# A change to a kernel

A Trainium2 kernel in Tile for eight cores. Each change is traced through the code before it is run; then its result is given, and at the end why.

## The inputs

From the reference program:

~~~python
kernel_name = 'mk_adaln_d1_jaxref_r8_c58ec4'
~~~

The reference program's inputs, by name, type and shape, before any split over the cores:

~~~text
L0_attn_x: bfloat16 [8, 512, 128]
L0_attn_wq: bfloat16 [1024, 128]
L0_attn_wk: bfloat16 [1024, 128]
L0_attn_wv: bfloat16 [1024, 128]
L0_attn_wo: bfloat16 [128, 1024]
L0_ffn_g_shared: bfloat16 [128]
L0_ffn_W1_s: bfloat16 [2, 128, 512]
L0_ffn_b1_s: bfloat16 [2, 512]
L0_ffn_W2_s: bfloat16 [2, 512, 128]
L0_ffn_b2_s: bfloat16 [2, 128]
L0_ffn_g_routed: bfloat16 [128]
L0_ffn_W1_r: bfloat16 [8, 128, 512]
L0_ffn_b1_r: bfloat16 [8, 512]
L0_ffn_W2_r: bfloat16 [8, 512, 128]
L0_ffn_b2_r: bfloat16 [8, 128]
L0_ffn_centroids: bfloat16 [128, 8]
L0_c: bfloat16 [8, 128]
L0_wmod: bfloat16 [128, 768]
~~~

## The kernel

This version passes the check below.

~~~python
from contextlib import ExitStack
from concourse import mybir, bass
import concourse.tile as tile
from concourse.masks import make_identity
from concourse.replica_groups import CoreAddress, get_dma_mask_from_physical, logical_to_physical_core_id
AF = mybir.ActivationFunctionType
ALU = mybir.AluOpType
BF = mybir.dt.bfloat16
F32 = mybir.dt.float32
ET = mybir.EngineType
SHIFT = -40.0
PSUM = bass.MemoryType.PSUM
def input_shard_spec():
    b = ("core_a", "core_b", "hbm")
    return {"L0_attn_x": (b, None, None), "L0_c": (b, None)}
def bc(ap, shape):
    return ap.broadcast_to(shape)
def kernel(tc, ins, outs):
    nc = tc.nc
    out = outs[0]
    V, A, G, T = nc.vector, nc.scalar, nc.gpsimd, nc.tensor
    with ExitStack() as es:
        cp = es.enter_context(tc.tile_pool(name="const", bufs=1))
        wp = es.enter_context(tc.tile_pool(name="work", bufs=2))
        es.enter_context(tc.manual_schedule(engines={ET.PE, ET.Activation, ET.DVE, ET.Pool}))
        xin = ins["L0_attn_x"]
        X0 = cp.tile([128, 128], BF, name="X0")
        X1 = cp.tile([128, 3, 128], BF, name="X1")
        col = cp.tile([128, 3], BF, name="col")
        W3 = [cp.tile([128, 8, 128], BF, name=f"W{i}") for i in range(3)]
        wmA = cp.tile([128, 256], BF, name="wmA")
        wmB = cp.tile([128, 512], BF, name="wmB")
        wo = cp.tile([128, 1024], BF, name="wo")
        b1t = cp.tile([10, 512], BF, name="b1t")
        b2 = cp.tile([10, 128], BF, name="b2")
        cen = cp.tile([128, 8], BF, name="cen")
        W1 = cp.tile([128, 10, 512], BF, name="W1")
        W2 = cp.tile([128, 10, 4, 128], BF, name="W2")
        def xg(g):
            return X0[:] if g == 0 else X1[:, g - 1, :]
        def qkv(i, k):
            return dict(out=W3[i][:], in_=ins[k].rearrange("(b p) c -> p b c" if i == 2 else "(p b) c -> p b c", b=8))
        nc.sync.dma_start(out=X0[:], in_=xin[0].rearrange("(h q p) c -> q h p c", h=2, q=4)[0])
        nc.scalar.dma_start(out=col[:, 0:1], in_=ins["L0_c"].rearrange("a c -> c a"))
        G.dma_start(out=wmA[:], in_=ins["L0_wmod"][:, 0:256])
        nc.sync.dma_start(**qkv(0, "L0_attn_wq"))
        nc.sync.dma_start(**qkv(1, "L0_attn_wk"))
        nc.sync.dma_start(**qkv(2, "L0_attn_wv"))
        for hf in range(2):
            nc.sync.dma_start(out=X1[64 * hf:64 * hf + 64], in_=xin[0, 256 * hf + 64:256 * hf + 256, :].rearrange("(g p) c -> p g c", p=64))
        nc.sync.dma_start(out=wmB[:], in_=ins["L0_wmod"][:, 256:768])
        nc.sync.dma_start(out=wo[:], in_=ins["L0_attn_wo"][:, :])
        nc.sync.dma_start(out=col[:, 1:2], in_=ins["L0_ffn_g_shared"][:].rearrange("(c a) -> c a", a=1))
        nc.sync.dma_start(out=col[:, 2:3], in_=ins["L0_ffn_g_routed"][:].rearrange("(c a) -> c a", a=1))
        nc.sync.dma_start(out=cen[:], in_=ins["L0_ffn_centroids"][:, :])
        nc.sync.dma_start(out=b1t[0:2, :], in_=ins["L0_ffn_b1_s"][:, :])
        nc.sync.dma_start(out=b1t[2:10, :], in_=ins["L0_ffn_b1_r"][:, :])
        nc.sync.dma_start(out=W1[:, 0:2], in_=ins["L0_ffn_W1_s"].rearrange("e c h -> c e h"))
        nc.sync.dma_start(out=W1[:, 2:10], in_=ins["L0_ffn_W1_r"].rearrange("e c h -> c e h"))
        nc.sync.dma_start(out=W2[:, 0:2], in_=ins["L0_ffn_W2_s"].rearrange("e (p k) c -> p e k c", k=4))
        nc.sync.dma_start(out=W2[:, 2:10], in_=ins["L0_ffn_W2_r"].rearrange("e (p k) c -> p e k c", k=4))
        nc.sync.dma_start(out=b2[0:8, :], in_=ins["L0_ffn_b2_r"][:, :])
        nc.sync.dma_start(out=b2[8:10, :], in_=ins["L0_ffn_b2_s"][:, :])
        b1k = cp.tile([128, 3, 128], BF, name="b1k")
        G.memset(b1k[:], 0.0)
        nc.sync.dma_start(out=b1k[0:4, 0, :], in_=ins["L0_ffn_b1_s"][0].rearrange("(p k) -> k p", k=4))
        for e in range(2):
            nc.sync.dma_start(out=b1k[0:4, e + 1, :], in_=ins["L0_ffn_b1_r"][e].rearrange("(p k) -> k p", k=4))
        A.preload_act_table_set("natural_log_exp_and_others")
        warm = cp.tile([128, 512], BF, name="warm")
        V.memset(warm[:], 0.0)
        idf = cp.tile([128, 128], F32, name="idf")
        make_identity(nc, idf[:])
        idb = cp.tile([128, 128], BF, name="idb")
        G.tensor_copy(idb[:], idf[:])
        mhalf = cp.tile([128, 3, 1], F32, name="mhalf")
        G.memset(mhalf[:], -0.5)
        ebase = cp.tile([128, 8], F32, name="ebase")
        G.memset(ebase[:], 2.718281828459045)
        hT, QT, KT, VA, OT = [], [], [], [], []
        for g in range(4):
            hT.append(cp.tile([128, 128], BF, name=f"hT{g}"))
            QT.append(cp.tile([128, 2, 16, 32], BF, name=f"QT{g}"))
            KT.append(cp.tile([128, 2, 16, 32], BF, name=f"KT{g}"))
            VA.append(cp.tile([128, 2, 2, 4, 65], BF, name=f"VA{g}"))
            OT.append(cp.tile([128, 8, 128], BF, name=f"OT{g}"))
            G.memset(VA[g][:, :, :, :, 64:65], 1.0)
        WT = [cp.tile([128, 1024], BF, name=f"WT{i}") for i in range(3)]
        WoT = cp.tile([128, 8, 128], BF, name="WoT")
        mrow = cp.tile([128, 4, 128], F32, name="mrow")
        gbb = cp.tile([128, 128], BF, name="gbb")
        saca = cp.tile([128, 2], F32, name="saca")
        b1T = cp.tile([128, 4, 10], F32, name="b1T")
        cenf = cp.tile([128, 8], F32, name="cenf")
        Rall = cp.tile([128, 8, 2, 4, 1], F32, name="Rall")
        xT = cp.tile([128, 512], BF, name="xT")
        lg = cp.tile([128, 4, 8], F32, name="lg")
        pw = cp.tile([128, 4, 8], F32, name="pw")
        nl = cp.tile([128, 4, 8], F32, name="nl")
        bounce = nc.dram_tensor("bounce", [512, 128], F32)
        base4 = cp.tile([128, 4, 128], F32, name="base4")
        bs4 = cp.tile([128, 4, 128], F32, name="bs4")
        psI = tc.tile_pool(name="psI", bufs=1, space=PSUM)
        pi_ = psI.__enter__()
        bk = [pi_.tile([128, 512], F32, name=f"bk{i}") for i in range(8)]
        def mt(shape, dt, name):
            return pm_.tile(shape, dt, tag="m", name=name)
        def small(name, n=1):
            return wp.tile([128, n], F32, tag=name, name=name)
        def rstd_pool(var, eps, tag):
            e, r = small(tag + "e"), small(tag + "r")
            G.tensor_scalar(e[:], var, eps, None, op0=ALU.add)
            G.tensor_tensor(r[:], e[:], mhalf[:, 0], op=ALU.pow)
            return r
        def rstd_act(var, eps, tag):
            e, r = small(tag + "e"), small(tag + "r")
            A.activation(e[:], var, AF.Ln, bias=eps)
            A.activation(r[:], e[:], AF.Exp, scale=-0.5)
            return r
        def stats(x, mv):
            st = small("bs6", 6)
            V.bn_stats(st[:], x)
            V.bn_aggr(mv, st[:])
        def ln1_t(g, xn):
            pt = mt([128, 128], BF, "pt")
            T.transpose(pt[:], xn[:], idb[:])
            return pt
        def ln1_b(g, pt):
            V.tensor_scalar(hT[g][:], pt[:], saca[:, 1:2], saca[:, 0:1], op0=ALU.mult, op1=ALU.add)
        def wtr(i, pa, pb):
            for b in range(8):
                T.transpose((pa if b < 5 else pb)[:, 128 * (b % 5):128 * (b % 5) + 128], W3[i][:, b, :], idb[:])
        def wev(i, pa, pb):
            for cp_, p, lo, n in ((V.tensor_copy, pa, 0, 5), (A.copy, pb, 5, 3)):
                cp_(WT[i][:].rearrange("h (c b q) -> h b c q", b=8, c=16)[:, lo:lo + n], p[:, 0:128 * n].rearrange("h (b c q) -> h b c q", b=n, c=16))
        def qkm(g, i, half, pq):
            for c in range(8):
                pos = 4 * (c % 2) + c // 2
                for hf in range(2):
                    T.matmul(pq[64 * hf:64 * hf + 64, 64 * pos:64 * pos + 64], lhsT=WT[i][:, 64 * (8 * half + c):64 * (8 * half + c) + 64],
                             rhs=hT[g][:, 64 * hf:64 * hf + 64], start=True, stop=True)
        def qkc(g, i, half, pq, copy, pp=slice(0, 2), lo=0, hi=8):
            copy((QT, KT)[i][g][:, pp, 8 * half + lo:8 * half + hi, :], pq[:].rearrange("p (c q t) -> p q c t", c=8, q=2)[:, pp, lo:hi, :])
        def qk(g, i, half, copy):
            pq = mt([128, 512], F32, "pq")
            qkm(g, i, half, pq)
            qkc(g, i, half, pq, copy)
        def vproj(g, hf, copy):
            wv = WT[2][:].rearrange("p (i j r) -> p i j r", i=2, j=4)
            pv = mt([128, 512], F32, "pv")
            for pp in range(2):
                for j in range(4):
                    T.matmul(pv[32 * j:32 * j + 32, 256 * pp:256 * pp + 256], lhsT=hT[g][:, 64 * hf + 32 * pp:64 * hf + 32 * pp + 32],
                             rhs=wv[:, :, j, :], start=True, stop=True, tile_position=(0, 32 * j))
            copy(VA[g][:, hf, :, :, 0:64], pv[:].rearrange("p (a b d) -> p a b d", a=2, b=4))
        VS = {}
        def vfull(g, hf, copy):
            if hf == 0:
                VS[g] = wp.tile([128, 16, 65], BF, tag="VS", name="VS")
                G.memset(VS[g][:, :, 64:65], 1.0)
            if hf < 2:
                pv = mt([128, 512], F32, "pv")
                T.matmul(pv[:], lhsT=hT[g][:], rhs=WT[2][:, 512 * hf:512 * hf + 512], start=True, stop=True)
                copy(VS[g][:].rearrange("p (j k) d -> p j k d", j=4)[:, :, 2 * hf:2 * hf + 2, 0:64], pv[:].rearrange("p (j r d) -> p j r d", j=4, r=2))
            if hf == 2:
                vb = nc.dram_tensor(f"vb{g}", [128, 1040], BF)
                nc.sync.dma_start(out=vb[:, :], in_=VS[g][:].rearrange("p c d -> p (c d)"))
                for h in range(4):
                    nc.sync.dma_start(out=VA[g][:, h // 2, h % 2, :, :].rearrange("p k d -> p (k d)"),
                                      in_=vb[32 * h:32 * h + 32, :].rearrange("t (j x) -> j t x", j=4))
        St, Pt, Ot = {}, {}, {}
        def S_(n):
            q, jb = n // 4, n % 4
            g, pp = q // 2, q % 2
            S = St[n] = ps_.tile([128, 2, 512], F32, tag="s", name="S")
            for hd in range(2):
                T.matmul(S[:, hd, :], lhsT=KT[g][64 * hd:64 * hd + 64, pp, 4 * jb:4 * jb + 4, :],
                         rhs=QT[g][64 * hd:64 * hd + 64, pp, :, :], start=True, stop=True)
        def E_(n):
            P = Pt[n] = wp.tile([128, 2, 512], BF, tag="P", name="P", bufs=6)
            A.activation(P[:], St.pop(n)[:], AF.Exp, scale=0.125, bias=SHIFT)
        def AV_(n):
            q, jb = n // 4, n % 4
            g, pp = q // 2, q % 2
            if jb == 0:
                Ot[q] = po_.tile([128, 2, 512], F32, tag="o", name="O")
            P = Pt.pop(n)
            O = Ot[q][:, :, 0:260].rearrange("p h (b d) -> p h b d", b=4)
            if n > 26 and jb < 3:
                T.matmul(Ot[q][:, 0, 260:512], lhsT=idb[:], rhs=warm[:, 0:252], start=(jb == 0), stop=False, skip_group_check=True)
            for hd in range(2):
                for ib in range(4):
                    T.matmul(O[:, hd, ib, :], lhsT=P[:, hd, 128 * ib:128 * ib + 128], rhs=VA[g][:, hd, pp, jb, :],
                             start=(jb == 0 and ib == 0 and not (n > 26 and hd == 0)), stop=(jb == 3 and ib == 3), skip_group_check=True)
            if jb == 3:
                norm(q)
        Ons = {}
        def norm(q):
            O = Ot.pop(q)[:, :, 0:260].rearrange("p h (b d) -> p h b d", b=4)
            V.reciprocal(Rall[:, q], O[:, :, :, 64:65])
            On = Ons[q] = wp.tile([128, 2, 4, 64], BF, tag="On", name="On", bufs=4)
            V.tensor_mul(On[:], O[:, :, :, 0:64], bc(Rall[:, q], [128, 2, 4, 64]))
        def otr(q):
            g, pp = q // 2, q % 2
            pT = mt([128, 2, 2, 128], BF, "pT")
            for hd in range(2):
                for i2 in range(2):
                    T.transpose(pT[:, hd, i2, :], Ons[q][:, hd, 2 * i2:2 * i2 + 2, :], idb[:])
            dst = OT[g][:].rearrange("p k (h q t) -> p h k q t", h=2, q=2)[:, :, :, pp, :]
            V.tensor_copy(dst, pT[:].rearrange("p h i (c t) -> p h (i c) t", c=4))
        st = [dict() for _ in range(4)]
        def post1(g):
            py = st[g]["py"] = mt([128, 128], F32, "py")
            T.matmul(py[:], lhsT=idb[:], rhs=xg(g), start=True, stop=False)
            for k in range(8):
                T.matmul(py[:], lhsT=OT[g][:, k, :], rhs=WoT[:, k, :], start=False, stop=(k == 7))
        def post2(g):
            py = st[g]["py"]
            mv = small("mv", 2)
            stats(py[:], mv[:])
            x1 = st[g]["x1"] = wp.tile([128, 128], F32, tag="x1", name="x1")
            V.tensor_copy(x1[:], py[:])
            r = rstd_pool(mv[:, 1:2], 1e-5, "b")
            u = st[g]["u"] = wp.tile([128, 128], F32, tag="u", name="u")
            G.tensor_scalar(u[:], x1[:], mv[:, 0:1], r[:], op0=ALU.subtract, op1=ALU.mult)
            G.tensor_mul(u[:], u[:], mrow[:, 2, :])
            G.tensor_add(u[:], u[:], mrow[:, 1, :])
        def msq(u, eps=0.0):
            junk = wp.tile([128, 128], F32, tag="junk", name="junk")
            ms = small("ms")
            V.tensor_tensor_reduce(junk[:], u[:], u[:], 1.0 / 128, eps, op0=ALU.mult, op1=ALU.add, accum_out=ms[:])
            return ms
        def post3(g):
            u = st[g]["u"]
            r2 = rstd_pool(msq(u)[:], 1.1920929e-07, "c")
            ur = st[g]["ur"] = wp.tile([128, 128], BF, tag="ur", name="ur")
            G.tensor_scalar(ur[:], u[:], r2[:], None, op0=ALU.mult)
        def post4(g, copy=V.tensor_copy):
            pt = mt([128, 128], BF, "ptu")
            T.transpose(pt[:], st[g]["ur"][:], idb[:])
            copy(xT[:].rearrange("c (h q t) -> c h q t", h=2, q=4)[:, :, g, :], pt[:].rearrange("c (h t) -> c h t", h=2))
        def post5(g):
            u, x1 = st[g]["u"], st[g]["x1"]
            pu = mt([128, 128], F32, "pu")
            T.transpose(pu[:], u[:], idf[:])
            uT = st[g]["uT"] = wp.tile([128, 128], F32, tag="uT", name="uT")
            V.tensor_copy(uT[:], pu[:])
            if g < 3:
                base(g)
        def post45(g):
            p = mt([128, 256], F32, "p45")
            pt, pu = p[:, 0:64].bitcast(BF), p[:, 128:256]
            T.transpose(pt, st[g]["ur"][:], idb[:])
            T.transpose(pu, st[g]["u"][:], idf[:])
            uT = st[g]["uT"] = wp.tile([128, 128], F32, tag="uT", name="uT")
            V.tensor_copy(xT[:].rearrange("c (h q t) -> c h q t", h=2, q=4)[:, :, g, :], pt.rearrange("c (h t) -> c h t", h=2))
            V.tensor_copy(uT[:], pu)
            base(g)
        def base(g):
            u, x1 = st[g]["u"], st[g]["x1"]
            G.tensor_mul(bs4[:, g], u[:], mrow[:, 3, :])
            G.tensor_add(bs4[:, g], bs4[:, g], x1[:])
        def rebase():
            for hf in range(2):
                nc.sync.dma_start(out=bounce[256 * hf:256 * hf + 256, :].rearrange("(q t) c -> t q c", q=4), in_=bs4[64 * hf:64 * hf + 64])
            nc.sync.dma_start(out=base4[:], in_=bounce[:, :].rearrange("(p t) c -> p t c", t=4))
        def post6(g):
            pl = mt([128, 8], F32, "pl")
            T.matmul(pl[:], lhsT=st[g]["uT"][:], rhs=cenf[:], start=True, stop=True)
            V.tensor_copy(lg[:, g, :], pl[:])
            V.tensor_scalar(nl[:, g, :], lg[:, g, :], -1.0, 87.0, op0=ALU.mult, op1=ALU.min)
            if g == 0:
                later.append(lambda: A.activation(pw[:, 0, :], nl[:, 0, :], AF.Exp))
        def pwr(g):
            G.tensor_tensor(pw[:, g, :], ebase[:], nl[:, g, :], op=ALU.pow)
        def chain1(g):
            py = st[g]["py"]
            mv = small("mv", 2)
            stats(py[:], mv[:])
            r = rstd_pool(mv[:, 1:2], 1e-5, "b")
            tt = wp.tile([128, 128], F32, tag="tt", name="tt")
            V.scalar_tensor_tensor(tt[:], in0=py[:], scalar=mv[:, 0:1], in1=mrow[:, 2, :], op0=ALU.subtract, op1=ALU.mult)
            x1 = st[g]["x1"] = wp.tile([128, 128], F32, tag="x1", name="x1")
            V.tensor_copy(x1[:], py[:])
            st[g]["tt"], st[g]["r"] = tt, r
        def chain2(g):
            u = st[g]["u"] = wp.tile([128, 128], F32, tag="u", name="u")
            V.scalar_tensor_tensor(u[:], in0=st[g]["tt"][:], scalar=st[g]["r"][:], in1=mrow[:, 1, :], op0=ALU.mult, op1=ALU.add)
            r2 = st[g]["r2"] = small("cr")
            G.tensor_tensor(r2[:], msq(u, 1.1920929e-07)[:], mhalf[:, 0], op=ALU.pow)
        def chain3(g):
            ur = st[g]["ur"] = wp.tile([128, 128], BF, tag="ur", name="ur")
            V.tensor_scalar(ur[:], st[g]["u"][:], st[g]["r2"][:], None, op0=ALU.mult)
        def warmup(k, n=512):
            for _ in range(k):
                T.matmul(bk[7][:, 0:n], lhsT=warm[:, 0:128], rhs=warm[:, 0:n], start=True, stop=True)
        warmup(7)
        mv0 = cp.tile([128, 2], F32, name="mv0")
        stats(X0[:], mv0[:])
        r0 = rstd_act(mv0[:, 1:2], 1e-5, "a")
        cf = small("cf")
        sl = small("sl")
        shl = cp.tile([128, 2], BF, name="shl")
        V.tensor_scalar(cf[:], col[:, 0:1], -87.0, None, op0=ALU.max)
        A.activation(sl[:], cf[:], AF.Exp, scale=-1.0)
        xn0 = wp.tile([128, 128], BF, tag="xn0", name="xn0")
        V.tensor_scalar(xn0[:], X0[:], mv0[:, 0:1], r0[:], op0=ALU.subtract, op1=ALU.mult)
        V.tensor_scalar(sl[:], sl[:], 1.0, None, op0=ALU.add)
        V.reciprocal(sl[:], sl[:])
        V.tensor_scalar(cf[:], col[:, 0:1], 1.0, None, op0=ALU.mult)
        V.tensor_scalar(shl[:, 0:1], sl[:], cf[:], None, op0=ALU.mult)
        V.scalar_tensor_tensor(shl[:, 1:2], in0=sl[:], scalar=cf[:], in1=shl[:, 0:1], op0=ALU.mult, op1=ALU.subtract)
        pt0 = bk[0][:].bitcast(BF)
        T.transpose(pt0[:, 0:128], xn0[:], idb[:])
        pm = bk[1]
        pwb = [bk[i][:].bitcast(BF) for i in range(2, 6)]
        wtr(0, pwb[0], pwb[1])
        for k in range(2):
            for q in range(2):
                T.matmul(pm[:, k:k + 1], lhsT=wmA[:, 128 * k:128 * k + 128], rhs=shl[:, q:q + 1], start=(q == 0), stop=(q == 1))
        wev(0, pwb[0], pwb[1])
        V.tensor_copy(saca[:, 0:1], pm[:, 0:1])
        V.tensor_scalar(saca[:, 1:2], pm[:, 1:2], 1.0, None, op0=ALU.add)
        V.tensor_scalar(hT[0][:], pt0[:, 0:128], saca[:, 1:2], saca[:, 0:1], op0=ALU.mult, op1=ALU.add)
        wtr(1, pwb[2], pwb[3])
        qkm(0, 0, 0, bk[6])
        qkm(0, 0, 1, bk[7])
        wev(1, pwb[2], pwb[3])
        qkc(0, 0, 0, bk[6], V.tensor_copy, slice(0, 1))
        qkc(0, 0, 1, bk[7], A.copy, slice(0, 1))
        qkm(0, 1, 0, bk[0])
        qkm(0, 1, 1, bk[1])
        qkc(0, 1, 0, bk[0], V.tensor_copy, slice(0, 1), 0, 4)
        qkc(0, 1, 0, bk[0], V.tensor_copy, slice(0, 1), 4, 8)
        qkc(0, 0, 1, bk[7], A.copy, slice(1, 2))
        qkc(0, 0, 0, bk[6], A.copy, slice(1, 2))
        qkc(0, 1, 1, bk[1], V.tensor_copy, slice(0, 1))
        qkc(0, 1, 0, bk[0], V.tensor_copy, slice(1, 2))
        qkc(0, 1, 1, bk[1], V.tensor_copy, slice(1, 2))
        psI.__exit__(None, None, None)
        pm_ = es.enter_context(tc.tile_pool(name="psM", bufs=2, space=PSUM, reuse_waits="tile"))
        psO = tc.tile_pool(name="psO", bufs=1, space=PSUM, reuse_waits="tile", side="right")
        po_ = psO.__enter__()
        psS = tc.tile_pool(name="psS", bufs=2, space=PSUM, reuse_waits="tile")
        ps_ = psS.__enter__()
        def wvt():
            p2 = mt([128, 1024], BF, "pw2")
            for b in range(8):
                T.transpose(p2[:, 128 * b:128 * b + 128], W3[2][:, b, :], idb[:])
            V.tensor_copy(WT[2][:], p2[:])
        S_(0)
        E_(0)
        S_(1)
        bg = {n: [] for n in range(33)}
        mvs = cp.tile([128, 3, 2], F32, name="mvs")
        r13 = cp.tile([128, 3, 1], F32, name="r13")
        xns = [cp.tile([128, 128], BF, name=f"xn{g}") for g in range(1, 4)]
        def ln1_next(gs, E):
            for g in gs:
                stats(X1[:, g, :], mvs[:, g, :])
            r = r13[:, gs[0]:gs[-1] + 1]
            G.tensor_scalar(r, mvs[:, gs[0]:gs[-1] + 1, 1:2], 1e-5, None, op0=ALU.add)
            G.tensor_tensor(r, r, mhalf[:, 0:len(gs)], op=ALU.pow)
            return lambda: [E.tensor_scalar(xns[g][:], X1[:, g, :], mvs[:, g, 0:1], r13[:, g], op0=ALU.subtract, op1=ALU.mult) for g in gs]
        def late_const():
            prow = mt([128, 512], F32, "prow")
            for q in range(2):
                T.matmul(prow[:], lhsT=bc(shl[:, q:q + 1], [128, 128]), rhs=wmB[:], start=(q == 0), stop=(q == 1))
            return prow
        def late_sign():
            for k in (0, 3):
                m = mrow[:, k, :]
                ge = wp.tile([128, 128], F32, tag="ge", name="ge")
                lt = wp.tile([128, 128], F32, tag="lt", name="lt")
                hi = wp.tile([128, 128], F32, tag="hi", name="hi")
                lo = wp.tile([128, 128], F32, tag="lo", name="lo")
                G.tensor_scalar(ge[:], m, 0.0, None, op0=ALU.is_ge)
                G.tensor_scalar(lt[:], m, 0.0, None, op0=ALU.is_lt)
                G.tensor_scalar(hi[:], m, 0.25, None, op0=ALU.max)
                G.tensor_scalar(lo[:], m, -0.25, None, op0=ALU.min)
                G.tensor_mul(ge[:], ge[:], hi[:])
                G.tensor_mul(lt[:], lt[:], lo[:])
                G.tensor_add(m, ge[:], lt[:])
            G.tensor_scalar(mrow[:, 2, :], mrow[:, 2, :], 1.0, None, op0=ALU.add)
            G.tensor_copy(gbb[:], mrow[:, 3, :])
        def late_b1():
            p = mt([128, 4, 10], BF, "pb1")
            for k in range(4):
                T.transpose(p[:, k, :], b1t[:].rearrange("e (p k) -> e k p", k=4)[:, k, :], idb[0:10, 0:10])
            V.tensor_copy(b1T[:], p[:])
            G.tensor_copy(cenf[:], cen[:])
        def w1s(e0, e1):
            V.tensor_scalar(W1[:, e0:e1], W1[:, e0:e1], col[:, 1 + (e0 >= 2):2 + (e0 >= 2)], None, op0=ALU.mult)
        def w2s(e):
            V.tensor_mul(W2[:, e], W2[:, e], bc(gbb[:].rearrange("p (a c) -> p a c", a=1), [128, 4, 128]))
        def w2p(e):
            G.tensor_mul(W2[:, e], W2[:, e], bc(gbb[:].rearrange("p (a c) -> p a c", a=1), [128, 4, 128]))
        def b2s():
            G.tensor_mul(b2[:], b2[:], gbb[0:10, :])
        def add(n, f, *a):
            bg[n].append(lambda: f(*a))
        def hTn(g):
            ln1_b(g, ln1_t(g, xns[g - 1]))
        def ga_wo(h):
            p = mt([128, 512], BF, "pwo")
            for k in range(4):
                T.transpose(p[:, 128 * k:128 * k + 128], wo[:, 512 * h + 128 * k:512 * h + 128 * k + 128], idb[:])
            V.tensor_mul(WoT[:, 4 * h:4 * h + 4], p[:].rearrange("p (k c) -> p k c", k=4), bc(mrow[:, 0:1, :], [128, 4, 128]))
        C = V.tensor_copy
        later = []
        def D(dst, src):
            later.append(lambda: A.copy(dst, src))
        ctx = {}
        add(0, lambda: ctx.__setitem__("x1", ln1_next([0], V)))
        add(0, wvt)
        add(1, vproj, 0, 0, D)
        add(1, lambda: ctx["x1"]())
        add(2, vproj, 0, 1, C)
        add(2, hTn, 1)
        add(3, lambda: D(mrow[:], late_const()[:].rearrange("p (k c) -> p k c", k=4)))
        add(3, lambda: ln1_next([1, 2], G)())
        add(4, qk, 1, 0, 0, C)
        add(4, qk, 1, 0, 1, D)
        add(5, late_sign)
        add(5, qk, 1, 1, 0, C)
        add(6, qk, 1, 1, 1, D)
        add(6, vproj, 1, 0, C)
        add(8, hTn, 2)
        add(8, vproj, 1, 1, D)
        add(9, qk, 2, 0, 0, D)
        add(9, qk, 2, 0, 1, C)
        add(11, ga_wo, 0)
        add(12, vfull, 2, 0, C)
        add(12, vfull, 2, 1, D)
        add(13, qk, 2, 1, 0, D)
        add(13, qk, 2, 1, 1, C)
        add(13, vfull, 2, 2, None)
        add(14, hTn, 3)
        add(15, ga_wo, 1)
        add(15, late_b1)
        add(16, vfull, 3, 0, D)
        add(17, vfull, 3, 1, C)
        add(18, vfull, 3, 2, None)
        add(18, w1s, 0, 1)
        add(19, qk, 3, 0, 0, C)
        add(19, w1s, 2, 3)
        add(20, qk, 3, 0, 1, D)
        add(21, qk, 3, 1, 0, C)
        add(22, w1s, 3, 4)
        add(23, qk, 3, 1, 1, C)
        for q in range(7):
            bg[4 * q + 6 - (q == 5) + (q == 6) + (q == 0)].insert(0, lambda q=q: otr(q))
        for g, t in enumerate(((17, 18, 20, 21, 23, 27), (24, 25, 26, 27, 28, None), (26, 27, 28, 29, None, None))):
            add(t[0], post1, g)
            bg[t[1]].insert(0, lambda g=g: chain1(g))
            add(t[2], chain2, g)
            add(t[3], chain3, g)
            if t[4]:
                bg[t[4]].insert(len(bg[t[4]]) * (g == 0), lambda g=g: post45(g))
            if t[5]:
                add(t[5], post6, g)
        add(19, b2s)
        add(15, w2p, 0)
        add(16, w2p, 2)
        add(19, w2p, 3)
        add(22, w2p, 4)
        add(25, w1s, 4, 5)
        avs = {3: [0], 4: [1], 5: [2, 3], 6: [], 7: [4, 5], 8: [6, 7]}
        for q in range(2, 8):
            avs[4 * q + 1] = []
            avs[4 * q + 2] = [4 * q, 4 * q + 1]
        avs[30], avs[31] = [28, 29, 30], []
        for n in range(7, 32):
            avs.setdefault(n, [n - 1])
        for n in range(32):
            if n + 1 < 32 and n > 0:
                S_(n + 1)
            if n > 0:
                E_(n)
            for f in later:
                f()
            later.clear()
            if n == 30:
                post6(1)
            for k in avs.get(n, []):
                AV_(k)
            for f in bg[n]:
                f()
        psS.__exit__(None, None, None)
        psH = es.enter_context(tc.tile_pool(name="psH", bufs=3, space=PSUM, reuse_waits="tile"))
        psX = es.enter_context(tc.tile_pool(name="psX", bufs=1, space=PSUM, reuse_waits="tile"))
        acc = cp.tile([128, 4, 128], F32, name="acc")
        G4 = cp.tile([128, 4, 10], F32, name="G4")
        gT = cp.tile([10, 512], F32, name="gT")
        gTb = cp.tile([10, 512], BF, name="gTb")
        GTs, Ys = {}, {}
        ORD = [0, 2, 3, 4, 5, 6, 7, 8, 9, 1]
        def up(i, lo=0, hi=256, rep=1):
            e, hb = ORD[i // 4], i % 4
            if i not in GTs:
                GTs[i] = wp.tile([128, 512], BF, tag="gl", name="gl", bufs=8)[:]
            n = hi - lo
            H = psH.tile([128, 2, n], F32, tag="h", name="H")
            for _ in range(rep):
                T.matmul(H[:], lhsT=W1[:, e, :].rearrange("c (p k) -> c k p", k=4)[:, hb, :],
                         rhs=xT[:].rearrange("c (h t) -> c h t", h=2)[:, :, lo:hi], start=True, stop=True)
            if n == 192:
                A.activation(GTs[i][:, 0:384].rearrange("p (q h t) -> p h q t", q=3, h=2), H[:].rearrange("p h (q t) -> p h q t", q=3), AF.Gelu, bias=b1T[:, hb, e:e + 1])
            else:
                A.activation(GTs[i].rearrange("p (h t) -> p h t", h=2)[:, :, lo:hi], H[:], AF.Gelu, bias=b1T[:, hb, e:e + 1])
        Ht, Yh = {}, {}
        def last_bias(k):
            H = Ht[k] = psH.tile([128, 4, 2, 64], F32, tag="h", name="H")
            T.matmul(H[:].rearrange("c k h t -> c k (h t)"), lhsT=b1k[:, k, :], rhs=bc(idb[:, 0:4].rearrange("p (k a) -> p k a", a=1), [128, 4, 128]),
                     start=True, stop=False, skip_group_check=True)
        def last_up(k):
            H = Ht[k]
            for hb in range(4):
                T.matmul(H[:, hb], lhsT=W1[:, ORD[k], :].rearrange("c (p k) -> c k p", k=4)[:, hb, :],
                         rhs=xT[:].rearrange("c (h t) -> c h t", h=2)[:, :, 192:256], start=False, stop=(hb == 3), skip_group_check=True)
            A.activation(G0[k][:, :, 384:512].rearrange("p k (h t) -> p k h t", h=2), H[:], AF.Gelu)
        def down_g(i, gs):
            k, hb = i // 4, i % 4
            if k not in Yh:
                Yh[k] = psX.tile([128, 4, 128], F32, name="Yx") if k == 2 else psY.tile([128, 4, 128], F32, tag="y", name="Y")
            for g in gs:
                T.matmul(Yh[k][:, g, :], lhsT=G0[k][:, hb, 128 * g:128 * g + 128], rhs=W2[:, ORD[k], hb, :],
                         start=(hb == 0 and g == 0), stop=(hb == 3 and g == 3), skip_group_check=True)
        def combine_g(k, gt):
            if k == 0:
                V.tensor_add(bs4[:], bs4[:], Yh[0][:])
                return
            for g in range(4):
                V.scalar_tensor_tensor(bs4[:, g], in0=Yh[k][:, g, :], scalar=gt[:, g, ORD[k] - 2:ORD[k] - 1], in1=bs4[:, g], op0=ALU.mult, op1=ALU.add)
        def down(i):
            k, hb = i // 4, i % 4
            e = ORD[k]
            if hb == 0:
                Ys[k] = mt([128, 4, 128], F32, "Ym") if k == 3 else psY.tile([128, 4, 128], F32, tag="y", name="Y")
            for t in range(4):
                T.matmul(Ys[k][:, t, :], lhsT=GTs[i].rearrange("h (p t) -> h t p", t=4)[:, t, :], rhs=W2[:, e, hb, :],
                         start=(hb == 0 and t == 0), stop=(hb == 3 and t == 3), skip_group_check=True)
        def router():
            sc = wp.tile([128, 4, 8], F32, tag="sc", name="sc")
            m8 = wp.tile([128, 4, 8], F32, tag="m8", name="m8")
            mk = wp.tile([128, 4, 8], F32, tag="mk", name="mk")
            sm = wp.tile([128, 4, 1], F32, tag="sm", name="sm")
            gt = wp.tile([128, 4, 10], F32, tag="gt", name="gt")
            V.memset(gt[:, :, 8:10], 1.0)
            for g in range(4):
                V.max(m8[:, g, :], lg[:, g, :])
            V.tensor_tensor(mk[:], lg[:], bc(m8[:, :, 1:2], [128, 4, 8]), op=ALU.is_ge)
            V.tensor_scalar(sc[:], pw[:], 1.0, None, op0=ALU.add)
            V.reciprocal(sc[:], sc[:])
            V.reduce_sum(sm[:], sc[:], axis=mybir.AxisListType.X)
            V.tensor_mul(mk[:], mk[:], sc[:])
            V.reciprocal(sm[:], sm[:])
            V.tensor_mul(gt[:, :, 0:8], mk[:], bc(sm[:], [128, 4, 8]))
            return gt
        def router1(gt):
            pg = mt([10, 4, 128], F32, "pg")
            for g in range(4):
                T.transpose(pg[:, g, :], gt[:, g, :], idf[:])
            V.tensor_copy(gT[:].rearrange("e (h q t) -> e q h t", h=2, q=4), pg[:].rearrange("e q (h t) -> e q h t", h=2))
            G.tensor_copy(gTb[:], gT[:])
        def router2():
            p4 = mt([128, 4, 10], F32, "p4")
            for t in range(4):
                T.transpose(p4[:, t, :], gT[:].rearrange("e (p t) -> e t p", t=4)[:, t, :], idf[0:10, 0:10])
            V.tensor_copy(G4[:], p4[:])
        def bias2():
            pb = mt([128, 4, 128], F32, "pb")
            for t in range(4):
                T.matmul(pb[:, t, :], lhsT=gTb[:].rearrange("e (p t) -> e t p", t=4)[:, t, :], rhs=b2[:], start=True, stop=True)
            V.tensor_add(acc[:], acc[:], pb[:])
        def combine(k, first=True):
            e = ORD[k]
            if first and k == 3:
                V.tensor_mul(acc[:], Ys[k][:], bc(G4[:, :, e - 2:e - 1], [128, 4, 128]))
                return
            for t in range(4):
                V.scalar_tensor_tensor(acc[:, t, :], in0=Ys[k][:, t, :], scalar=G4[:, t, e - 2:e - 1], in1=acc[:, t, :], op0=ALU.mult, op1=ALU.add)
        ones = cp.tile([128, 1], BF, name="ones")
        G.memset(ones[:], 1.0)
        okh = cp.tile([128, 64], BF, name="okh")
        okl = cp.tile([128, 64], BF, name="okl")
        cnt = cp.tile([1, 1], F32, name="cnt")
        flag = cp.tile([1, 1], mybir.dt.int32, name="flag")
        def guard0():
            R = Rall[:].rearrange("p q h b a -> p (q h b a)")
            G.tensor_scalar(okh[:], R, 1e25, None, op0=ALU.is_le)
            G.tensor_scalar(okl[:], R, 1e-30, None, op0=ALU.is_ge)
            G.tensor_mul(okh[:], okh[:], okl[:])
        def guard1():
            pk = guard["pk"] = mt([1, 64], F32, "pk")
            T.matmul(pk[:], lhsT=ones[:], rhs=okh[:], start=True, stop=True)
        def guard2():
            V.reduce_sum(cnt[:], guard["pk"][:], axis=mybir.AxisListType.X)
            V.tensor_scalar(flag[:], cnt[:], 8191.5, None, op0=ALU.is_lt)
        guard = {}
        NE = 12
        G0 = [cp.tile([128, 4, 512], BF, name=f"G0_{k}") for k in range(3)]
        for i in range(NE):
            GTs[i] = G0[i // 4][:, i % 4, :]
        AV_(31)
        A.preload_act_table_set("gelu_and_others")
        post4(2, A.copy)
        for i in range(4):
            up(i, 0, 192)
        otr(7)
        post5(2)
        pwr(1)
        up(4, 0, 192)
        post1(3)
        chain1(3)
        w1s(5, 6)
        post6(2)
        psO.__exit__(None, None, None)
        psY = es.enter_context(tc.tile_pool(name="psY", bufs=2, space=PSUM, side="right", reuse_waits="tile"))
        for i in range(5, NE):
            up(i, 0, 192)
            if i == 6:
                chain2(3)
            if i == 8:
                w1s(6, 7)
            down_g(i - 5, range(3))
        chain3(3)
        last_bias(0)
        down_g(NE - 5, range(3))
        last_bias(1)
        down_g(NE - 4, range(3))
        post4(3)
        post5(3)
        pwr(2)
        last_up(0)
        last_bias(2)
        last_up(1)
        last_up(2)
        post6(3)
        pwr(3)
        base(3)
        for i in range(NE - 3, NE):
            down_g(i, range(3))
        L = 3
        gt = router()
        guard0()
        for i in range(NE, 40 + L):
            if i < 40:
                up(i)
            if i < NE + 3:
                for hb in range(4):
                    down_g(4 * (i - NE) + hb, (3,))
            else:
                down(i - L)
            k = (i - L) // 4
            if (i - L) % 4 == 1:
                if k + 2 < 10:
                    w2s(ORD[k + 2])
                if k + 4 < 10:
                    w1s(ORD[k + 4], ORD[k + 4] + 1)
            if i == NE + 3:
                router1(gt)
                combine_g(0, gt)
                combine_g(1, gt)
            if i == NE + 5:
                router2()
                combine_g(2, gt)
                rebase()
            if i == 33:
                guard1()
            if i == 36:
                guard2()
            if i == 30:
                bias2()
            if (i - L) % 4 == 3:
                if 2 < k < 9:
                    combine(k)
                if k == 6:
                    V.tensor_add(acc[:], acc[:], base4[:])
        OBf = cp.tile([128, 4, 128], BF, name="OBf")
        def final():
            V.tensor_add(OBf[:], Ys[9][:], acc[:])
        final()
        def exact_pair(q):
            g, pp = q // 2, q % 2
            On = Ons[q] = wp.tile([128, 2, 4, 64], BF, tag="On", name="On", bufs=4)
            mx, ls = small("mx", 8), small("ls", 8)
            def score(k):
                hs = slice(64 * (k // 4), 64 * (k // 4) + 64)
                S = psH.tile([128, 512], F32, tag="h", name="Sx")
                T.matmul(S[:], lhsT=QT[g][hs, pp, 4 * (k % 4):4 * (k % 4) + 4, :], rhs=KT[g][hs, pp, :, :], start=True, stop=True)
                return S
            for k in range(8):
                V.reduce_max(mx[:, k:k + 1], score(k)[:], axis=mybir.AxisListType.X)
            V.tensor_scalar(mx[:], mx[:], -0.125, None, op0=ALU.mult)
            O = mt([128, 8, 64], F32, "Ox")
            for k in range(8):
                P = wp.tile([128, 512], BF, tag="Px", name="Px")
                A.activation(P[:], score(k)[:], AF.Exp, scale=0.125, bias=mx[:, k:k + 1], accum_out=ls[:, k:k + 1])
                pT = mt([128, 4, 128], BF, "pPT")
                for jb in range(4):
                    T.transpose(pT[:, jb, :], P[:, 128 * jb:128 * jb + 128], idb[:])
                PT = wp.tile([128, 4, 128], BF, tag="PTx", name="PTx")
                A.copy(PT[:], pT[:])
                for jb in range(4):
                    T.matmul(O[:, k, :], lhsT=PT[:, jb, :], rhs=VA[g][:, k // 4, pp, jb, 0:64],
                             start=(k == 0 and jb == 0), stop=(k == 7 and jb == 3), skip_group_check=True)
            V.reciprocal(ls[:], ls[:])
            V.tensor_mul(On[:].rearrange("p h b d -> p (h b) d"), O[:], bc(ls[:].rearrange("p (k a) -> p k a", a=1), [128, 8, 64]))
            otr(q)
        def exact():
            for g in range(4):
                exact_pair(2 * g)
                exact_pair(2 * g + 1)
                post1(g)
                chain1(g)
                chain2(g)
                chain3(g)
                post4(g)
                post5(g)
                post6(g)
                if g > 0:
                    pwr(g)
                if g == 3:
                    base(g)
            for f in later:
                f()
            later.clear()
            rebase()
            gt = router()
            router1(gt)
            router2()
            GTs.clear()
            for k in range(10):
                for hb in range(4):
                    up(4 * k + hb)
                for hb in range(4):
                    down(4 * k + hb)
                if k == 0:
                    V.tensor_add(acc[:], Ys[0][:], base4[:])
                    bias2()
                elif k < 9:
                    combine(k, False)
            final()
        bad = nc.values_load(flag[0:1, 0:1], min_val=0, max_val=1)
        with tc.If(bad > 0):
            exact()
        NC = 4
        every = [cp.tile([128, 8, 512], BF, name=f"every{h}") for h in range(NC)]
        OBr = OBf[:].rearrange("p g c -> p (g c)")
        outr = out.rearrange("b (p t) c -> p b (t c)", t=4)
        with tc.collective(replica_groups=[list(range(8))], shared_outs=[e[:] for e in every], sems=NC) as cc:
            for arm in tc.SwitchCoreId([ET.Pool, ET.SP], n=256):
                rank = arm.logical % 8
                phys = [logical_to_physical_core_id(arm.logical - rank + r, arm.node_id_4) for r in range(8)]
                mask = [get_dma_mask_from_physical(p, phys[0]) for p in phys]
                root = CoreAddress.from_physical(phys[0])
                chunks = [slice(128 * h // NC, 128 * (h + 1) // NC) for h in range(NC)]
                if rank:
                    for h, s in enumerate(chunks):
                        cc.remote_dma(every[h][s, rank, :], OBr[s, :], remote_sem=cc.sems[h], pid=root.pnc, routing_id=root.rid, dma_engine_mask=mask[rank])
                else:
                    cc.wait_entry_barrier(synchronizes=[e[:] for e in every])
                    nc.sync.dma_start(out=outr[:, 0, :], in_=OBr)
                    for h, s in enumerate(chunks):
                        cc.wait_inc(cc.sems[h], sum(m.bit_count() for m in mask[1:]), acquire=[every[h][:]])
                        nc.sync.dma_start(out=outr[s, 1:8, :], in_=every[h][s, 1:8, :])
~~~

## The check

Each version is built for the chip and then run in the instruction-level simulator with its race detector on. The run must end, and the outputs must be finite and agree with the reference within bounds. A version can fail by a data race, a semaphore race, a deadlock, NaN or inf, wrong values, a read of memory that it has not written, or a refusal by the build. The simulator fills memory that was never written with NaN and refuses most reads of bytes that still belong to an earlier tile. Tile gives a tile its slot at its first write; tiles of one tag take their slots in the order in which the code first writes them, while other ready work may be reordered; a deadlock over slots is found when the kernel is built.

## Change 1, to the kernel above

~~~diff
--- before.py
+++ after.py
@@ -605,48 +605,49 @@
         AV_(31)
         A.preload_act_table_set("gelu_and_others")
         post4(2, A.copy)
-        for i in range(4):
+        for i in range(3):
             up(i, 0, 192)
         otr(7)
+        up(3, 0, 192)
         post5(2)
-        pwr(1)
         up(4, 0, 192)
         post1(3)
         chain1(3)
         w1s(5, 6)
-        post6(2)
         psO.__exit__(None, None, None)
         psY = es.enter_context(tc.tile_pool(name="psY", bufs=2, space=PSUM, side="right", reuse_waits="tile"))
         for i in range(5, NE):
             up(i, 0, 192)
-            if i == 6:
+            if i == 5:
                 chain2(3)
+                post6(2)
             if i == 8:
                 w1s(6, 7)
             down_g(i - 5, range(3))
         chain3(3)
         last_bias(0)
         down_g(NE - 5, range(3))
-        last_bias(1)
-        down_g(NE - 4, range(3))
         post4(3)
         post5(3)
         pwr(2)
+        last_bias(1)
         last_up(0)
-        last_bias(2)
-        last_up(1)
-        last_up(2)
         post6(3)
         pwr(3)
         base(3)
-        for i in range(NE - 3, NE):
-            down_g(i, range(3))
+        last_bias(2)
+        last_up(1)
+        down_g(NE - 4, range(3))
+        last_up(2)
         L = 3
         gt = router()
         guard0()
         for i in range(NE, 40 + L):
             if i < 40:
                 up(i)
+            if i == NE:
+                for j in range(NE - 3, NE):
+                    down_g(j, range(3))
             if i < NE + 3:
                 for hb in range(4):
                     down_g(4 * (i - NE) + hb, (3,))
@@ -658,12 +659,14 @@
                     w2s(ORD[k + 2])
                 if k + 4 < 10:
                     w1s(ORD[k + 4], ORD[k + 4] + 1)
-            if i == NE + 3:
+            if i == NE + 4:
                 router1(gt)
                 combine_g(0, gt)
+            if i == NE + 6:
+                router2()
                 combine_g(1, gt)
-            if i == NE + 5:
-                router2()
+                combine(3)
+            if i == NE + 7:
                 combine_g(2, gt)
                 rebase()
             if i == 33:
@@ -673,7 +676,7 @@
             if i == 30:
                 bias2()
             if (i - L) % 4 == 3:
-                if 2 < k < 9:
+                if 3 < k < 9:
                     combine(k)
                 if k == 6:
                     V.tensor_add(acc[:], acc[:], base4[:])
~~~

### Trace

1. The diff, in order.
 - The prologue loop becomes `range(3)`, and `up(3, 0, 192)` moves after `otr(7)`: psH tag "h", psM tag "m".
 - `pwr(1)` is deleted after `post5(2)`: a Pool write of `pw[:, 1, :]`.
 - `post6(2)` moves into the `range(5, NE)` loop at i == 5; `chain2(3)` moves from i == 6 to i == 5: `lg`, `nl`, tags "m", "u", "ms", "junk".
 - `last_bias(1)`, `last_bias(2)`, `last_up(1)`, `last_up(2)` and `down_g(NE - 4)` are reordered: psH, psX, `G0`.
 - `down_g(9..11, range(3))` move into the main loop after `up(NE)`.
 - `router1` and `combine_g(0)` go to i = 16; `router2`, `combine_g(1)` and `combine(3)` to i = 18; `combine_g(2)` and `rebase` to i = 19.
 - The generic combine condition becomes `3 < k < 9`.

2. Prologue reorder. `up(3)` needs `xT` for groups 0 to 2. `post4(2, A.copy)` writes the group 2 columns earlier in the text, and groups 0 and 1 come from `post45`. psH has three slots, and each H is freed by its own Gelu. `otr(7)` needs `Ons[7]` from `AV_(31)`, which precedes it. Nothing here breaks.

3. `post6(2)` and `chain2(3)`. `post6(2)` reads `st[2]["uT"]`, written by `post5(2)` before the loop. The tag "uT" has two buffers, and `uT` of group 3 is written only in `post5(3)`, later. Its `pl` takes a psM slot: is one available? `py` of group 3 is read in `chain1(3)` (statistics, `tt`, `x1`), all before the loop, so no cycle arises. `chain2(3)` reads `tt` and `r` from `chain1(3)` and precedes `chain3(3)`. `lg[:, 2, :]` is still written before `router()`.

4. psH order at the tail. New order: bias 0, bias 1, up 0, bias 2, up 1, up 2. At most two of these tiles wait at once: after `last_up(0)`, tile 0 is freed by its Gelu; then tiles 1 and 2 are open. Three slots are enough. Each group starts with `last_bias` (`start=True`) in its own bank, and `last_up` accumulates with `start=False`, ending at hb = 3. `last_up(0)` needs `xT` columns 192:256, written by `post4(3)` before it. This closes.

5. `down_g` order. For k = 2 the sequence is `down_g(8)` after `last_up(1)`, then 9, 10, 11 at i = 12 after `up(12)`, then the `(3,)` columns at i = 14. Only hb = 0, g = 0 carries `start=True`. The Trainium skill's PSUM page says that `first_mm` clears the written bits over the whole bank, so the later first write into column group 3 overwrites and then accumulates. The operands for 9 to 11 are columns 0:384 of `G0[2]`, written by `up(9..11, 0, 192)`. Column group 3 is written by `last_up(2)` before the loop. For k = 0, the `(3,)` matmuls at i = 12 follow the first three groups. `stop` falls at hb = 3, g = 3, the last in each group. This closes.

6. Slots in psY. `Yh[0]` and `Yh[1]` hold both slots; `Yh[2]` is in psX. `Ys[3]` uses psM. The next psY tile is `Ys[4]`, first written by `down(16)` at i = 19. `combine_g(0)` at i = 16 and `combine_g(1)` at i = 18 come before it, so both slots are released in program order. `combine_g(2)` at i = 19 frees only psX, and nothing waits for that tile except `rebase`, after it.

7. Slots in psM around the router. `Ym` opens at i = 15 (`down(12)`). `pg` at i = 16 takes the other slot and is freed by the DVE copy into `gT`. `p4` at i = 18 takes that slot again. `combine(3)` follows `router2()` in the same iteration, after `down(15)` has completed the group in the text. `G4` is written by `router2()` before the read. Could `p4` be waiting for `Ym`'s slot, whose release needs `G4`? Only if slots rotate strictly; Tile allocates from a free pool, and `pg`'s slot is free. This closes.

8. Combine once only: `combine(3)` was at (i − L) % 4 == 3 with k = 3, thus i = 18, the same iteration as now. The condition `3 < k < 9` prevents a second call. `acc` is first written by it with a `tensor_mul`, before `combine(4)` at i = 22, the `base4` addition at k = 6 (i = 30) and `bias2` at i = 30. `rebase` at i = 19 follows `combine_g(2)`, so `bs4` is complete.

9. The deleted `pwr(1)`. Who now writes `pw[:, 1, :]`? `post6(0)` queues `A.activation(pw[:, 0, :], ...)` in `later`, flushed at n = 28. `pwr(2)` and `pwr(3)` write slices 2 and 3. `post6(1)` at n = 30 writes `lg[:, 1, :]` and `nl[:, 1, :]` only, since its `if g == 0` excludes the exponential. The added lines contain no `pwr(1)`. The `pwr(g)` in `exact()` lies inside `tc.If(bad > 0)`, after the router, so it cannot supply the first read.

10. The reader. `router()` runs `V.tensor_scalar(sc[:], pw[:], 1.0, None, op0=ALU.add)` over the full [128, 4, 8] tile. Slice g = 1 (8 floats, 32 bytes per partition) has no writer. Is an earlier value possible there? `pw` is in the "const" pool with bufs=1, opened first, with its own name as tag, so no earlier tile lived in those bytes. The simulator holds NaN in them.

11. Consequence if the read were let through: `sc[:, 1]` is NaN, the reciprocal and `reduce_sum` keep it, `mk` times `sc` is NaN even where the mask is 0, and `gt[:, 1, 0:8]` reaches `combine_g` and `G4`, then `acc` and the output. Every core executes this on every schedule.

12. Weighing. The slot orders, PSUM groups and moved reads close. The single fault is certain: `router()` reads `pw[:, 1, :]`, which nothing has written. The read comes before any output, and the NaN in the output is its consequence, so the unwritten read is forecast as the first failure, with NaN as the nearby alternative label.

Verdict before the run: it reads memory that it has not written, or goes out of bounds (chance of passing: 2 in 100).

### Result

The version read memory that it had not written, or went out of bounds.

~~~text
concourse.bass_interp.WorkerFailure: Worker process crashed during simulation: 1 (exit code 1), 2 (exit code 1), 3 (exit code 1), 4 (exit code 1), 5 (exit code 1), 6 (exit code 1), 7 (exit code 1), 8 (exit code 1)
Worker 1 raised RuntimeError: Attempt to read data for sbuf tensor pw_192 (id: 58) accessed memory that's partially uninitialized
(The other workers' errors are in this exception's `raised`, and on stderr.)
~~~

## Trying a fix

Steps 9 and 10 of the trace found this fault. The message's `pw_192` is the tile `pw`, and "partially uninitialized" is its slice `pw[:, 1, :]`, read whole in `router()`. The repair has to restore `pwr(1)` after `post6(1)` has written `nl[:, 1, :]`, at its old place after `post5(2)`.

~~~diff
--- before.py
+++ after.py
@@ -611,4 +611,5 @@
         up(3, 0, 192)
         post5(2)
+        pwr(1)
         up(4, 0, 192)
         post1(3)
~~~

With `pwr(1)` back, slice 0 comes from the queued Exp and slices 1 to 3 from `pwr`, so `router()` reads a fully written tile. The call adds one Pool instruction on const tiles and takes no slot. The remaining risk is a fault that the crash hid, in the moved `post6(2)` or the reordered tail; the orders traced for these close. Chance of passing: 88 in 100.

The patched version passed the check.

The run confirms that the restored `pwr(1)` completes `pw` before `router()` reads it; the patched version was not run on a chip. The patch cures the fault: the missing values are computed, not filled in. It gives up only the deletion of that line, and every other edit of the change stays. Those hunks passed together, so no single one is proven alone. The code shows no second place to mend.

## Why change 1 failed

The rule that decides the case is the check's own: a VectorE read of memory that was never written is refused, and such a read of a whole tile needs a writer for each of its slices. Before the change, `pwr(1)` after `post5(2)` was what protected the full-tile read in `router()`.

A chip would be harmed as well (not run): by the code, group 1's gates would be computed from whatever those bytes held, and they enter the output through `combine_g` and `combine`.

The trace in hindsight. Steps 9 and 10 decided it and hold: the list of writers of `pw` by slice, then the full-tile read in `router()`. Step 7 rested on allocation from a free pool, and step 11 was a conditional outcome that the refusal pre-empted. The patched version keeps every other edit and passed, so the doubts about `psM` slots in step 7, `psY` slots in step 6 and the reordered `down_g` calls in step 5 are settled for the simulator, for these edits taken together.

To carry over. When a change moves or deletes a call that fills one slice of a tile, list the writer of every slice before the first read of the whole tile, leaving out writers that sit in a later conditional branch.
